# A change to a kernel

A Trainium2 kernel in raw Bass. Each change is traced through the code before it is run; then its result is given, and at the end why.

## The inputs

The reference program's inputs, by name, type and shape:

~~~text
x: float32 [4, 256, 256]
ctx_1024: float32 [4, 256, 128]
pos_1xS: int32 [1, 256]
mask_BxS_ik0: int32 [4, 256]
mask_BxS2_bk0: bool [4, 256]
L0_xattn_W_mem: float32 [256, 128]
L0_xattn_W_gate: float32 [256, 512]
L0_xattn_b_gate: float32 [256]
L0_xattn_norm_w: float32 [256]
L1_xattn_ln_in_w: float32 [256]
L1_xattn_ln_post_attn_w: float32 [256]
L1_xattn_ln_post_cross_w: float32 [256]
L1_xattn_v_qkv: float32 [256, 768]
L1_xattn_l_qkv: float32 [256, 768]
L1_xattn_v_dense: float32 [256, 256]
L1_xattn_l_dense: float32 [256, 256]
L1_xattn_cq_w: float32 [256, 128]
L1_xattn_ckv_w: float32 [128, 256]
L1_xattn_cdense_w: float32 [128, 256]
L1_xattn_v_gate: float32 [256, 688]
L1_xattn_v_up: float32 [256, 688]
L1_xattn_v_down: float32 [688, 256]
L1_xattn_l_gate: float32 [256, 688]
L1_xattn_l_up: float32 [256, 688]
L1_xattn_l_down: float32 [688, 256]
L2_xattn_ln_q_g: float32 [256]
L2_xattn_ln_q_b: float32 [256]
L2_xattn_Wq: float32 [256, 1024]
L2_xattn_Wkv: float32 [128, 2048]
L2_xattn_Wo: float32 [1024, 256]
L2_xattn_attn_gate: float32 [1]
L2_xattn_ln_ff_g: float32 [256]
L2_xattn_ln_ff_b: float32 [256]
L2_xattn_W1: float32 [256, 1024]
L2_xattn_W2: float32 [1024, 256]
L2_xattn_ff_gate: float32 [1]
L3_xattn_W_mem: float32 [256, 128]
L3_xattn_W_gate: float32 [256, 512]
L3_xattn_b_gate: float32 [256]
L3_xattn_norm_w: float32 [256]
~~~

## The kernel

This version passes the check below. Parts that the changes do not touch are left out, as marked.

~~~python
from contextlib import ExitStack
from itertools import chain
import numpy as np
import concourse.bass as bass
from concourse import mybir
F32 = mybir.dt.float32
F32R = mybir.dt.float32r
BF16 = mybir.dt.bfloat16
I32 = mybir.dt.int32
U8 = mybir.dt.uint8
ALU = mybir.AluOpType
ACT = mybir.ActivationFunctionType
AX = mybir.AxisListType
P = 128
BATCH, S, D = 4, 256, 256
# ... lines 16 to 19 left out
ST = S // P
HEADS = 16
HIDDEN = 688
IC = -(-HIDDEN // P)
REST = HIDDEN - (IC - 1) * P
I_PAD = IC * P
INNER = 1024
NC2 = INNER // P
BIG = 2.0 ** 100
SELF, CROSS, LATENT = range(3)
# ... lines 30 to 39 stand in the diff
        at.append(at[-1] + s)
    return at
GM_MEM, GM_GATE, GM_END = columns(D, 2 * DC * D)
(A_VQKV, A_LQKV, A_VDENSE, A_LDENSE, A_CQ, A_CKV, A_CDENSE, A_END) = columns(
    DC * 3 * D, DC * 3 * D, DC * D, DC * D, DC * P, 2 * P, D)
(M_VGATE, M_LGATE, M_VUP, M_LUP, M_END) = columns(*[DC * I_PAD] * 4)
(M_VDOWN, M_LDOWN, M_DOWN_END) = columns(IC * D, (IC - 1) * D)
(Q_WQ, Q_WKV, Q_END) = columns(DC * INNER, 2 * INNER)
(F_WO, F_W1, F_W2, F_END) = columns(NC2 * D, DC * INNER, NC2 * D)
VECTORS = ["L0_xattn_b_gate", "L0_xattn_norm_w", "L1_xattn_ln_in_w", "L1_xattn_ln_post_cross_w",
           "L1_xattn_ln_post_attn_w", "L2_xattn_ln_q_g", "L2_xattn_ln_q_b", "L2_xattn_ln_ff_g",
           "L2_xattn_ln_ff_b", "L3_xattn_b_gate", "L3_xattn_norm_w"]
# ... lines 52 to 59 stand in the diff
(T_COS, T_SIN, T_PLACE, T_END) = columns(ST * P, ST * P, 4 * PLACE_COLS)
(KB_IDENT, KB_CAUSAL, KB_CAUSAL_T, KB_SEL, KB_ONEROW, KB_END) = columns(P, P, P, 8, P)
class Signal:
    def __init__(self, sem, per_pass):
        self.sem, self.per_pass = sem, per_pass
    def at(self, it, k):
        return self.sem, it * self.per_pass + k
class Steps:
    def __init__(self, engine, raised, it):
        self.engine, self.raised, self.it, self.n = engine, raised, it, 0
    def done(self, instruction):
        self.n += 1
        instruction.then_inc(self.raised.sem, 1)
        self.engine.wait_ge(*self.raised.at(self.it, self.n))
def alternate(first, second):
    for _ in first:
# ... lines 76 to 101 left out
def build(nc, x_d, ctx_d, pos_d, expert_d, keep_row_d, keep_col_d, gm_d, l1a_d, l1m_d, l1d_d, l2q_d, l2f_d,
          vec_d, const_d, constb_d, trig_d, out_d):
    with ExitStack() as stack:
        def sb(name, cols, dt=F32):
            return stack.enter_context(nc.sbuf_tensor(name, [P, cols], dt))
        def signal(name, per_pass=1):
            return Signal(stack.enter_context(nc.semaphore(name)), per_pass)
# ... lines 109 to 112 left out
        const = sb("const", K_END)
# ... lines 114 to 118 left out
        weights_in = {n: signal(f"weights_in_{n}") for n in ("gm", "l1a", "l1m", "l1d", "l2q", "l2f")}
        const_in = signal("const_in")
        onehot_ready = signal("onehot_ready")
        trig_done = signal("trig_done")
        trig_ready = signal("trig_ready")
# ... lines 124 to 130 stand in the diff
                def s(name, per_pass=1):
                    return signal(f"{name}_{'AB'[t]}", per_pass)
                def m(name, cols, dt=F32):
                    return sb(f"{name}_{'AB'[t]}", cols, dt)
                self.ps = stack.enter_context(nc.psum_tensor(f"ps_{'AB'[t]}", [P, 4, 512], F32))
                self.x = m("x", DC * S)
                self.ctx = m("ctx", S)
# ... lines 138 to 144 stand in the diff
                self.big2 = m("big2", NC2 * S)
                self.probs = m("probs", 2 * 512)
                self.xn = m("xn", DC * S)
                self.xv = m("xv", DC * S)
                self.xl = m("xl", DC * S)
                self.sq = self.probs[:, 0:DC * S]
                self.rstd = m("rstd", S)
                self.recip = m("recip", 2 * S)
                self.is_v = m("is_v", S)
                self.keep_col = m("keep_col", ST, U8)
                self.keep_row = m("keep_row", S, U8)
                self.key_bias = m("key_bias", ST)
                self.mask_row = m("mask_row", S, BF16)
                self.max = m("max", ST * HEADS)
                self.max_parts = m("max_parts", ST * 32, BF16)
                self.max_rows = m("max_rows", S, BF16)
                self.stat = m("stat", 8)
# ... lines 162 to 170 stand in the diff
                self.gm_scores = s("gm_scores", 2)
                self.gm_max = s("gm_max", 2)
                self.gm_exp = s("gm_exp", 4)
# ... lines 174 to 209 left out
                self.key_lo = s("key_lo", 16)
                self.key_ready = s("key_ready", 48)
                self.scores = s("scores", 48)
                self.max_ready = s("max_ready", 48)
                self.max_split = s("max_split", 4)
                self.max_turned = s("max_turned", 4)
# ... lines 216 to 224 stand in the diff
                self.silu_ready = s("silu_ready", 6)
                self.hidden = s("hidden", 6)
                self.w1_done = s("w1_done", 4)
                self.gelu_ready = s("gelu_ready", 4)
            def unit(self, u, part):
                at = (u % 2) * 2048 + part * 1024
                return self.kz[:, at:at + 1024]
            def x_part(self, i, part, lo=0, hi=S):
                return self.chunk(self.q, 4 * part + i, lo, hi)
            def chunk(self, tile, c, lo=0, hi=S):
                return tile[:, c * S + lo:c * S + hi]
# ... lines 236 to 246 stand in the diff
        def w(tile, at, chunk, lo, hi, width):
            return tile[:, at + chunk * width + lo:at + chunk * width + hi]
        def up_unit(m):
            n = 8 if m < IC - 1 else 4
            return ffn_w[:, 0:M_END].rearrange("p (n i) -> p n i", i=I_PAD)[:, 0:n, m * P:(m + 1) * P]
        def w1_unit(u):
            return ffn_w[:, F_W1:F_W2].rearrange("p (n i) -> p n i", i=INNER)[:, :, u * 512:(u + 1) * 512]
# ... lines 254 to 256 left out
        ident = const[:, K_IDENT:K_IDENT + P]
        ones = const[:, K_ONES:K_ONES + P]
        rot = const[:, K_ROT:K_ROT + P]
        identb = constb[:, KB_IDENT:KB_IDENT + P]
# ... lines 261 to 267 stand in the diff
            for L in lanes:
                sp.sem_inc(L.out_in_dram.sem, 16)
            sp.dma_start(const[:], const_d).then_inc(const_in.sem, 16)
            sp.dma_start(pos_i[:], pos_d.rearrange("a s -> (a s)").partition_broadcast(P))\
                .then_inc(const_in.sem, 16)
            sp.dma_start(lanes[1].big[:, 0:T_END], trig_d).then_inc(const_in.sem, 16)
            sp.dma_start(gm_w[:], gm_d[0]).then_inc(weights_in["gm"].sem, 16)
            with sp.Fori(0, PAIRS) as it:
                for L in lanes:
                    n = it * LANES + L.t
                    sp.dma_start(L.ctx[:], ctx_d[bass.ds(n, 1)].rearrange("a p n -> (a p) n"))\
                        .then_inc(L.inputs_in.sem, 16)
                    sp.dma_start(L.xin[:], x_d[bass.ds(n, 1)].rearrange("a p n -> (a p) n"))\
                        .then_inc(L.inputs_in.sem, 16)
                for L in lanes:
                    n = it * LANES + L.t
                    sp.dma_start(L.expert_i[:],
                                 expert_d[bass.ds(n, 1)].rearrange("a s -> (a s)").partition_broadcast(P))\
                        .then_inc(L.masks_in.sem, 16)
                    sp.dma_start(L.keep_col[:], keep_col_d[bass.ds(n, 1)].bitcast(U8).rearrange("a (p n) -> (a p) n", p=P))\
                        .then_inc(L.masks_in.sem, 16)
                    sp.dma_start(L.keep_row[0:1, :], keep_row_d[bass.ds(n, 1)].bitcast(U8)).then_inc(L.masks_in.sem, 16)
                sp.dma_start(attn_w[:], l1a_d).then_inc(weights_in["l1a"].sem, 16)
                sp.dma_start(ffn_w[:], l1m_d).then_inc(weights_in["l1m"].sem, 16)
# ... lines 292 to 298 stand in the diff
                sp.dma_start(attn_w[:, 0:Q_END], l2q_d).then_inc(weights_in["l2q"].sem, 16)
                for L in lanes:
                    sp.wait_ge(*L.up_done.at(it, IC))
                sp.dma_start(ffn_w[:, 0:F_END], l2f_d).then_inc(weights_in["l2f"].sem, 16)
                for L in lanes:
                    sp.wait_ge(*L.gate_done.at(it, 2))
                sp.dma_start(gm_w[:], gm_d[0]).then_inc(weights_in["gm"].sem, 16)
            sp.wait_ge(weights_in["gm"].sem, 16 + PAIRS * 32)
            for L in lanes:
                sp.wait_ge(L.out_in_dram.sem, 16 + PAIRS * 16)
        @block.gpsimd
        def _(pool):
            def wait(sem, value):
                pool.wait_ge(sem, value)
                pool.sem_inc(pool_waits.sem, 1)
            with pool.Fori(0, PAIRS) as it:
                for L in lanes:
                    nc.gpsimd.memset(L.max_rows[:], 0.0)
# ... lines 317 to 341 stand in the diff
                    for h in range(HEADS):
                        t = h // SHARE[a]
                        if h % (2 * SHARE[a]) == 0:
                            wait(*L.k_saved.at(it, n + t // 2 + 1))
                        if h == 8 and a == SELF:
                            wait(*L.k_stacked.at(it, 4))
                        mask, maxima = own + h % SHARE[a], K_SEL + h
                        nc.gpsimd.tensor_scalar(L.chunk(L.kz, h), L.chunk(L.big, t), const[:, mask:mask + 1],
                                                const[:, maxima:maxima + 1], ALU.mult, ALU.add)\
                            .then_inc(L.key_ready.sem, 1)
                def latent_keys_lo(L, half):
                    wait(*L.scores_t.at(it, 2 * HEADS + 8 * half))
                    for h in range(8):
                        if h % 4 == 0:
                            wait(*L.k2_lo.at(it, 2 * half + h // 4 + 1))
                        nc.gpsimd.tensor_scalar(L.chunk(L.kz, 8 + h), L.chunk(L.big, 4 + h // 2),
                                                const[:, K_HALF + h % 2:K_HALF + h % 2 + 1], None, ALU.mult)\
                            .then_inc(L.key_lo.sem, 1)
# ... lines 360 to 375 stand in the diff
            pe.wait_ge(const_in.sem, 80)
            pe.wait_ge(onehot_ready.sem, 1)
            for half, table in enumerate((T_COS, T_SIN)):
                for c in range(ST):
                    last = mm(lanes[0].half(0, half), lanes[1].big[:, table + c * P:table + (c + 1) * P],
                              lanes[0].chunk(lanes[0].big, c), start=(c == 0), stop=(c == ST - 1))
            last.then_inc(trig_done.sem, 1)
            with pe.Fori(0, PAIRS) as it:
# ... lines 384 to 479 left out
                def stack_queries_and_keys(L, a):
                    n = 1 + (a == CROSS)
                    tiles = HEADS // SHARE[a]
# ... lines 483 to 487 left out
                    for what, (hi, lo) in enumerate(((Q_HI, Q_LO), (K_HI, K_LO))):
                        for t in range(tiles):
                            bank = t // 2 if a == SELF else t // 2 + 2 * (1 - what)
# ... lines 491 to 493 left out
                            if a == SELF and what == 1 and t % 2 == 0:
                                pe.wait_ge(*L.q_ready.at(it, bank + 1))
# ... lines 496 to 501 left out
                def query(L, a, h):
                    tile = h % 8 // 2 if a == LATENT else h // SHARE[a]
                    return lambda lo, hi, part=0: L.chunk(L.q, 4 * part + tile, lo, hi)
                def scores_for_max(L, block, h):
                    a, h0, heads = BLOCKS[block]
                    n0 = a * HEADS + h0
                    if h == 0:
                        if a < LATENT:
                            pe.wait_ge(*L.k_saved.at(it, [4, 6][a]))
                        if a == LATENT:
                            pe.wait_ge(*L.q2_lo.at(it, 2 * block - 2))
                            pe.wait_ge(*L.masks_ready.at(it, 1))
                        else:
                            pe.wait_ge(*L.q_ready.at(it, 4 + 2 * (a == CROSS)))
                    pe.wait_ge(*L.key_ready.at(it, n0 + h + 1))
                    if h >= 4:
                        pe.wait_ge(*L.max_ready.at(it, n0 + h - 3))
                    bank, q = h % 4, query(L, a, h)
                    for qt in range(ST):
                        keys = L.chunk(L.kz, h)
                        last = mm(L.half(bank, qt), q(qt * P, (qt + 1) * P), keys,
                                  start=True, stop=(a == CROSS))
                        if a == SELF:
                            last = mm(L.half(bank, qt, qt * P, (qt + 1) * P), identb,
                                      constb[:, KB_CAUSAL:KB_CAUSAL + P], start=False, stop=True)
                        elif a == LATENT:
                            last = mm(L.half(bank, qt), onerow, L.mask_row[:], start=False, stop=True)
                    last.then_inc(L.scores.sem, 1)
                def turn_max(L, block):
                    a, h0, heads = BLOCKS[block]
                    pe.wait_ge(*L.max_split.at(it, block + 1))
                    pe.wait_ge(*L.max_ready.at(it, a * HEADS + h0 + heads))
                    turned = L.ps[0:32, 3, 0:P].bitcast(BF16)
                    for qt in range(ST):
                        last = nc.tensor.transpose(turned[:, qt * P:(qt + 1) * P],
                                                   L.max_parts[:, qt * 32:(qt + 1) * 32], identb)
                    last.then_inc(L.max_turned.sem, 1)
# ... lines 539 to 553 stand in the diff
                            last = mm(out, keys, q(0, S), start=True, stop=(a == CROSS))
                            if a == SELF:
                                last = mm(L.half(bank, 1 - kt, kt * P, (kt + 1) * P), identb,
                                          constb[:, KB_CAUSAL_T:KB_CAUSAL_T + P], start=False, stop=True)
                            elif a == LATENT:
                                if kt == 1:
                                    pe.wait_ge(*L.key_lo.at(it, h0 + h + 1))
                                mm(out, keys, q(0, S, 1), start=False, stop=False)
                                mm(out, L.chunk(L.kz, 8 + h, kt * P, (kt + 1) * P), q(0, S),
# ... lines 563 to 591 stand in the diff
                    for m in range(DC):
                        i = 0
                        for at, src in ((A_VDENSE, L.xv), (A_LDENSE, L.xl)):
                            if m == 0 and i == DC:
                                pe.wait_ge(*L.split.at(it, 2))
                            for c in range(DC):
                                last = mm(L.half(0, m), w(attn_w, at, c, m * P, (m + 1) * P, D),
                                          L.chunk(src, c), start=(i == 0), stop=(i == 3))
                                i += 1
                    last.then_inc(L.added_done.sem, 1)
                def cross_qkv(L):
                    pe.wait_ge(*L.normed.at(it, 3))
                    for c in range(DC):
                        mm(L.half(0, 0), w(attn_w, A_CQ, c, 0, P, P), L.chunk(L.xn, c),
                           start=(c == 0), stop=(c == DC - 1))
                    mm(L.half(0, 1), attn_w[:, A_CKV:A_CKV + P], L.ctx[:], start=True, stop=True)\
                        .then_inc(L.cross_done.sem, 1)
                    for kt in range(ST):
                        last = mm(L.ps[:, 1, kt * P:(kt + 1) * P], L.ctx[:, kt * P:(kt + 1) * P],
# ... lines 611 to 617 stand in the diff
                    last.then_inc(L.added_done.sem, 1)
                def experts_up(L):
                    pe.wait_ge(*L.x_lo.at(it, 1))
                    for m in range(IC):
# ... lines 622 to 624 left out
                        for half in range(2):
                            if m < IC - 1 or half == 0:
                                last = product(L.half(m % 4, half), lambda part: L.unit(m, part),
# ... lines 628 to 631 left out
                def experts_down(L):
                    if L.t == 0:
                        pe.wait_ge(weights_in["l1d"].sem, it * 16 + 16)
                    for m in range(DC):
                        i = 0
                        for k in range(IC):
# ... lines 638 to 643 left out
                            if m == DC - 1 and k == IC - 1:
                                last.then_inc(L.added_done.sem, 1)
                            yield
                def latent_v(L):
# ... lines 648 to 650 left out
                    for j in range(4):
                        kt, n = j // 2, j % 2
                        mm(L.ps[:, j, :], L.ctx[:, kt * P:(kt + 1) * P],
                           attn_w[:, Q_WKV + INNER + n * 512:Q_WKV + INNER + (n + 1) * 512],
                           start=True, stop=True).then_inc(L.v_done.sem, 1)
                def latent_k(L, half):
                    if half == 0:
                        pe.wait_ge(*L.v_saved.at(it, 4))
                    for m in range(4):
                        last = mm(L.half(m // 2, m % 2),
                                  attn_w[:, Q_WKV + (4 * half + m) * P:Q_WKV + (4 * half + m + 1) * P],
                                  L.ctx[:], start=True, stop=True)
                        if m % 2:
                            last.then_inc(L.k_done.sem, 1)
                def latent_q(L, half):
# ... lines 666 to 672 stand in the diff
                                      w(attn_w, Q_WQ, c, (4 * half + m) * P, (4 * half + m + 1) * P, INNER),
                                      L.chunk(L.xn, c), start=(c == 0), stop=(c == DC - 1))
                        if m % 2:
                            last.then_inc(L.q2_done.sem, 1)
# ... lines 677 to 683 stand in the diff
                                      L.chunk(L.big2, k), start=(k == 0), stop=(k == NC2 - 1))
                    last.then_inc(L.added_done.sem, 1)
                def ffn_up(L):
                    pe.wait_ge(*L.x_lo.at(it, 2))
                    for m in range(NC2):
# ... lines 689 to 692 left out
                        for t, (c, a, b) in enumerate(terms):
                            last = mm(L.half(m // 2, m % 2), L.unit(u, a)[:, c * 512 + at:c * 512 + at + P],
# ... lines 695 to 698 left out
                def ffn_down(L):
                    for m in range(DC):
                        for k in range(NC2):
# ... lines 702 to 705 left out
                            if m == DC - 1 and k == NC2 - 1:
                                last.then_inc(L.added_done.sem, 1)
# ... lines 708 to 812 left out
        def _(act):
            fn = nc.scalar.activation
# ... lines 815 to 817 left out
            fn(tanh_gates[:], vec[:, VEC_GATES:VEC_GATES + 2], ACT.Tanh).then_inc(tanh_ready.sem, 1)
# ... lines 819 to 821 left out
            fn(sin[:], lanes[0].half(0, 1), ACT.Copy).then_inc(trig_ready.sem, 1)
            with act.Fori(0, PAIRS) as it:
# ... lines 824 to 832 left out
                def gm_exp(L, g):
                    act.wait_ge(*L.gm_max.at(it, g + 1))
                    for qt in range(ST):
                        fn(L.chunk(L.big, qt), L.half(2, qt), ACT.Exp, bias=L.stat[:, 2 + qt:3 + qt],
                           scale=D ** -0.5, accum_out=L.stat[:, 4 + qt:5 + qt]).then_inc(L.gm_exp.sem, 1)
                def gm_context_save(L, g):
                    act.wait_ge(*L.gm_context.at(it, g + 1))
                    fn(L.xv[:], L.ps[:, 0, :], ACT.Copy).then_inc(L.gm_context_saved.sem, 1)
# ... lines 841 to 846 left out
                def rstd(L, n):
# ... lines 848 to 852 left out
                    fn(L.rstd[:], L.rstd[:], ACT.Exp, scale=-0.5).then_inc(L.rstd_ready.sem, 1)
                def x_hi(L):
                    act.wait_ge(*L.split.at(it, 3))
                    fn(L.q[:, 0:512], L.xv[:], ACT.Copy)
                    fn(L.q[:, 512:1024], L.xl[:], ACT.Copy).then_inc(L.x_hi.sem, 1)
                def xn_hi(L):
                    act.wait_ge(*L.normed.at(it, 6))
                    fn(L.q[:, 0:512], L.xn[:], ACT.Copy).then_inc(L.x_hi.sem, 1)
                def w1_hi(L, u):
                    act.wait_ge(weights_in["l2f"].sem, it * 16 + 16)
                    act.wait_ge(*L.scores_t.at(it, 3 * HEADS))
# ... lines 864 to 881 left out
                def self_hi(L):
                    act.wait_ge(*L.rotated.at(it, 1))
                    fn(L.parts[:, 0:1024], L.big[:, 1024:2048], ACT.Copy).then_inc(L.hi_ready.sem, 1)
                def cross_hi(L):
                    act.wait_ge(*L.cross_done.at(it, 1))
                    act.wait_ge(*L.scores_t.at(it, HEADS))
                    fn(L.parts[:, 0:512], L.ps[:, 0, :], ACT.Copy).then_inc(L.hi_ready.sem, 1)
                def stacked_queries(L, a):
                    n = 0 if a == SELF else 4
                    if a == CROSS:
                        act.wait_ge(*L.scores_t.at(it, HEADS))
# ... lines 893 to 896 left out
                def stacked_keys(L, a):
                    n = 0 if a == SELF else 4
                    for j in range(HEADS // SHARE[a] // 2):
                        act.wait_ge(*L.k_stacked.at(it, n + j + 1))
                        fn(L.big[:, j * 512:(j + 1) * 512], L.ps[:, j, :], ACT.Copy)\
                            .then_inc(L.k_saved.sem, 1)
                def latent_k_hi(L, half):
                    for j in range(2):
                        act.wait_ge(*L.k_done.at(it, 2 * half + j + 1))
                        if half:
                            act.wait_ge(*L.key_ready.at(it, 40))
                            act.wait_ge(*L.key_lo.at(it, 8))
                        fn(L.big[:, j * 512:(j + 1) * 512].bitcast(F32R), L.ps[:, j, :], ACT.Copy)\
                            .then_inc(L.k_saved.sem, 1)
                def latent_v_save(L):
# ... lines 912 to 919 stand in the diff
                    if half == 0:
                        act.wait_ge(*L.scores_t.at(it, 2 * HEADS))
                    for j in range(2):
                        act.wait_ge(*L.q2_done.at(it, 2 * half + j + 1))
                        fn(L.q[:, j * 512:(j + 1) * 512], L.ps[:, 2 + j, :], ACT.Copy)\
                            .then_inc(L.q2_saved.sem, 1)
                def max_save(L, block):
                    a = BLOCKS[block][0]
                    act.wait_ge(*L.max_turned.at(it, block + 1))
                    turned = L.ps[0:32, 3, 0:P].bitcast(BF16)
                    if a == LATENT:
                        act.wait_ge(*L.rows_cleared.at(it, 1))
                        fn(L.max_rows[0:32, :], turned, ACT.Copy).then_inc(L.max_saved.sem, 2)
                    else:
                        for lo, hi in ((0, 2), (2, HEADS // SHARE[a])):
                            fn(L.q[96:P, lo * S:hi * S].rearrange("p (t s) -> p t s", s=S),
                               turned.unsqueeze(1).to_broadcast([32, hi - lo, S]), ACT.Copy)\
# ... lines 937 to 968 stand in the diff
                        yield
                        if m + 2 < IC:
                            up_hi(L, m + 2)
# ... lines 972 to 975 left out
                        fn(L.probs[0:rows, (m % 2) * 512:(m % 2) * 512 + S], L.half(m % 4, 0)[0:rows],
                           ACT.Silu).then_inc(L.silu_ready.sem, 1)
                        yield
                def gelu(L):
                    for j in range(4):
                        act.wait_ge(*L.w1_done.at(it, j + 1))
                        fn(L.big[:, j * 512:(j + 1) * 512], L.ps[:, j, :], ACT.Gelu)\
# ... lines 983 to 1091 left out
        def _(dve):
            tt = nc.vector.tensor_tensor
# ... lines 1094 to 1104 left out
            with dve.Fori(0, PAIRS) as it:
# ... lines 1106 to 1117 left out
                def gm_max(L, g):
# ... lines 1119 to 1121 left out
                    ts(L.stat[:, 2:4], L.stat[:, 0:2], -D ** -0.5, None, ALU.mult).then_inc(L.gm_max.sem, 1)
# ... lines 1123 to 1128 left out
                def gm_turned_save(L, g):
                    dve.wait_ge(*L.gm_turned.at(it, g + 1))
                    nc.vector.tensor_copy(L.big[:, 512:1024], L.ps[:, 3, :]).then_inc(L.gm_turned_saved.sem, 1)
# ... lines 1132 to 1136 left out
                def square(L, src):
                    step.done(tt(L.sq[:], src[:], src[:], ALU.mult))
                    tt(L.chunk(L.sq, 0), L.chunk(L.sq, 0), L.chunk(L.sq, 1), ALU.add).then_inc(L.sq_ready.sem, 1)
# ... lines 1140 to 1152 left out
                def split(L, n, src):
# ... lines 1154 to 1156 left out
                    tt(L.xl[:], src, L.xv[:], ALU.subtract).then_inc(L.split.sem, 1)
                def x_lo(L):
                    dve.wait_ge(*L.x_hi.at(it, 1))
                    tt(L.q[:, 1024:1536], L.xv[:], L.q[:, 0:512].bitcast(F32), ALU.subtract)
                    tt(L.q[:, 1536:2048], L.xl[:], L.q[:, 512:1024].bitcast(F32), ALU.subtract)\
                        .then_inc(L.x_lo.sem, 1)
                def xn_lo(L):
                    dve.wait_ge(*L.x_hi.at(it, 2))
                    tt(L.q[:, 1024:1536], L.xn[:], L.q[:, 0:512].bitcast(F32), ALU.subtract)\
                        .then_inc(L.x_lo.sem, 1)
                def w1_lo(L, u):
                    dve.wait_ge(*L.w_hi.at(it, IC + u + 1))
                    hi, lo = (L.unit(IC + u, part).rearrange("p (n i) -> p n i", i=512) for part in range(2))
                    tt(lo, w1_unit(u), hi.bitcast(F32), ALU.subtract).then_inc(L.w_lo.sem, 1)
                def up_lo(L, m):
                    dve.wait_ge(*L.w_hi.at(it, m + 1))
                    n = 8 if m < IC - 1 else 4
                    hi, lo = (L.unit(m, part)[:, 0:n * P].rearrange("p (n i) -> p n i", i=P)
                              for part in range(2))
# ... lines 1176 to 1184 stand in the diff
                    dve.wait_ge(*L.qk_saved.at(it, 2))
                    tt(lines(L.big2[:, 0:1024], 4), lines(L.big[:, 0:1024], 4), spread(cos[:], 4), ALU.mult)
                    dve.wait_ge(*L.rot_done.at(it, 1))
                    step.done(tt(lines(L.big2[:, 1024:2048], 4),
                                 L.ps[:, 0:2, :].rearrange("p b (n s) -> p (b n) s", s=S), spread(sin[:], 4),
                                 ALU.mult))
                    last = tt(L.big[:, 1024:2048], L.big2[:, 0:1024], L.big2[:, 1024:2048], ALU.add)
                    last.then_inc(L.rotated.sem, 1)
                    dve.wait_ge(*L.rotated.at(it, 1))
                def self_lo(L):
                    dve.wait_ge(*L.hi_ready.at(it, 1))
                    tt(L.parts[:, 1024:2048], L.big[:, 1024:2048], L.parts[:, 0:1024].bitcast(F32),
                       ALU.subtract).then_inc(L.lo_ready.sem, 1)
                def cross_lo(L):
                    dve.wait_ge(*L.hi_ready.at(it, 2))
                    tt(L.parts[:, 512:1024], L.ps[:, 0, :], L.parts[:, 0:512].bitcast(F32),
                       ALU.subtract).then_inc(L.lo_ready.sem, 1)
                def latent_keys_hi(L, half):
                    dve.wait_ge(*L.scores_t.at(it, 2 * HEADS + 8 * half))
                    for h in range(8):
                        if h % 4 == 0:
                            dve.wait_ge(*L.k_saved.at(it, 6 + 2 * half + h // 4 + 1))
                        ts(L.chunk(L.kz, h), L.chunk(L.big, h // 2), const[:, K_HALF + h % 2:K_HALF + h % 2 + 1],
                           None, ALU.mult).then_inc(L.key_ready.sem, 1)
                def latent_k_lo(L, half):
                    for j in range(2):
                        dve.wait_ge(*L.k_saved.at(it, 6 + 2 * half + j + 1))
                        tt(L.big[:, 1024 + j * 512:1024 + (j + 1) * 512], L.ps[:, j, :],
                           L.big[:, j * 512:(j + 1) * 512], ALU.subtract).then_inc(L.k2_lo.sem, 1)
                def latent_q_lo(L, half):
                    for j in range(2):
                        dve.wait_ge(*L.q2_saved.at(it, 2 * half + j + 1))
                        tt(L.q[:, 1024 + j * 512:1024 + (j + 1) * 512], L.ps[:, 2 + j, :],
# ... lines 1218 to 1227 stand in the diff
                    a, h0, heads = BLOCKS[block]
                    mx = L.max[:, 0:ST * heads].rearrange("p (q h) -> p q h", q=ST)
                    dve.wait_ge(*L.scores.at(it, a * HEADS + h0 + h + 1))
                    if a == SELF:
                        nc.vector.tensor_reduce(mx[:, 0:1, h], L.ps[:, h % 4, 0:P], AX.X, ALU.max)
                        last = nc.vector.tensor_reduce(mx[:, 1:2, h], L.ps[:, h % 4, S:2 * S], AX.X, ALU.max)
                    else:
                        last = nc.vector.tensor_reduce(mx[:, :, h], L.ps[:, h % 4, :].rearrange(
                            "p (q k) -> p q k", q=ST), AX.X, ALU.max)
                    last.then_inc(L.max_ready.sem, 1)
                    if h < heads - 1:
                        return
                    dve.wait_ge(*L.max_ready.at(it, a * HEADS + h0 + heads))
                    parts = L.max_parts[:].rearrange("p (q r) -> p q r", q=ST)[:, :, 0:2 * heads]\
                        .rearrange("p q (n h) -> p q n h", n=2)
                    step.done(nc.vector.tensor_copy(parts[:, :, 0, :], mx))
# ... lines 1244 to 1259 stand in the diff
                    src = L.ps[:, 2:4, 0:S] if n == 2 else L.ps[:, 0, :].rearrange("p (c s) -> p c s", s=S)
                    x = L.x[:].rearrange("p (c s) -> p c s", s=S)
                    if n < 3:
                        last = tt(x, src, x, ALU.add)
                    else:
                        if n == 3:
                            dve.wait_ge(tanh_ready.sem, 1)
                        last = stt(out=x, in0=src, scalar=tanh_gates[:, n - 3:n - 2], in1=x,
                                   op0=ALU.mult, op1=ALU.add)
# ... lines 1269 to 1422 left out
def tables():
# ... lines 1424 to 1429 left out
    const = np.zeros((P, K_END), f)
    const[:, K_IDENT:K_IDENT + P] = np.eye(P)
    const[:, K_ONES:K_ONES + P] = 1.0
    for r in range(P):
        j = r % dim
        const[r + dim // 2 if j < dim // 2 else r - dim // 2, K_ROT + r] = -1.0 if j < dim // 2 else 1.0
    trig = np.zeros((P, T_END), f)
    for at, table in ((T_COS, np.cos(emb)), (T_SIN, np.sin(emb))):
        spread = table[:, rows % dim]
        for c in range(ST):
            trig[:, at + c * P:at + (c + 1) * P] = spread[c * P:(c + 1) * P]
    used = rows[:96]
    const[used, K_OWN16 + used % 32 // 16] = 1.0
    const[used, K_OWN8 + used % 32 // 8] = 1.0
    for h in range(HEADS):
# ... lines 1445 to 1450 stand in the diff
    b[:, KB_IDENT:KB_IDENT + P] = np.eye(P)
    for j in range(4):
        for i, one in enumerate(PLACE_BLOCKS):
# ... lines 1454 to 1460 left out
    return const, (b.view(np.uint32) >> 16).astype(np.uint16), trig
def kernel(**inputs):
# ... lines 1463 to 1474 left out
        at = (IC - 1) * P + 64
# ... lines 1476 to 1481 left out
    const, constb, trig = tables()
# ... lines 1483 to 1515 left out
~~~

## The check

Each version is built for the chip and then run in the instruction-level simulator with its race detector on. The run must end, and the outputs must be finite and agree with the reference within bounds. A version can fail by a data race, a semaphore race, a deadlock, NaN or inf, wrong values, a read of memory that it has not written, or a refusal by the build. The simulator fills memory that was never written with NaN and refuses most reads of bytes that still belong to an earlier tile.

## Change 1, to the kernel above

~~~diff
--- before.py
+++ after.py
@@ -30,10 +30,19 @@
 BLOCKS = [(SELF, 0, 16), (CROSS, 0, 16), (LATENT, 0, 8), (LATENT, 8, 8)]
 HEAD_DIM = [16, 8, 64]
 SCALE = [16 ** -0.5, 8 ** -0.5, 64 ** -0.5]
-GROUP = [4, 8, 1]
 SHARE = [2, 4]
-V_PAD = 56
-VROW = V_PAD + HEADS * P
+GROUP = [8, 16, 2]
+TILES = [4, 4, 2]
+TILE = [32, 32, 64]
+V_AT = [0, ST * 512, 2 * ST * 512]
+V_ROW = [512, 512, INNER]
+V_END = V_AT[LATENT] + ST * INNER
+def head_order(a, h0, heads):
+    order = []
+    for g in range(h0, h0 + heads, GROUP[a]):
+        turns = GROUP[a] // TILES[a]
+        order += [g + turns * j + i for i in range(turns) for j in range(TILES[a])]
+    return order
 def columns(*sizes):
     at = [0]
     for s in sizes:
@@ -52,8 +61,8 @@
 VEC = {n: DC * i for i, n in enumerate(VECTORS)}
 VEC_GATES = DC * len(VECTORS)
 VEC_END = VEC_GATES + 2
-(K_IDENT, K_ONES, K_ROT, K_OWN16, K_OWN8, K_SEL, K_HALF, K_IOTA, K_EPS, K_END) = columns(
-    P, P, P, 2, 4, HEADS, 2, 1, 2)
+(K_IDENT, K_ONES, K_ROT, K_OWN16, K_OWN8, K_SEL, K_HALF, K_IOTA, K_EPS, K_SUM16, K_SUM8, K_END) = columns(
+    P, P, P, 2, 4, HEADS, 2, 1, 2, 48, 56)
 PLACE_BLOCKS = "110010100"
 PLACE_COLS = 32 * len(PLACE_BLOCKS)
 Q_HI, Q_LO, K_HI, K_LO = (PLACE_BLOCKS.index(x) for x in ("1010", "0100", "1100", "0010"))
@@ -124,7 +133,7 @@
         tanh_ready = signal("tanh_ready")
         pool_waits = signal("pool_waits")
         vec_step = signal("vec_step", 74)
-        act_step = signal("act_step", 58)
+        act_step = signal("act_step", 36)
         class Lane:
             def __init__(self, t):
                 self.t = t
@@ -138,7 +147,7 @@
                 self.kz = m("kz", HEADS * S, F32R)
                 self.parts = self.kz[:, 8 * S:16 * S]
                 self.q = m("q", NC2 * S, F32R)
-                self.v = m("v", ST * VROW)
+                self.v = m("v", V_END)
                 self.xin = self.v[:, 0:DC * S]
                 self.expert_i = self.v[:, DC * S:DC * S + S].bitcast(I32)
                 self.big = m("big", NC2 * S)
@@ -162,9 +171,8 @@
                 self.inputs_in = s("inputs_in")
                 self.masks_in = s("masks_in")
                 self.out_in_dram = s("out_in_dram", 16)
-                self.v_cleared = s("v_cleared", 2)
+                self.v_cleared = s("v_cleared")
                 self.rows_cleared = s("rows_cleared")
-                self.v_resized = s("v_resized", 2)
                 self.masks_ready = s("masks_ready")
                 self.mem_done = s("mem_done", 4)
                 self.mem_saved = s("mem_saved", 4)
@@ -216,9 +224,9 @@
                 self.max_saved = s("max_saved", 8)
                 self.scores_t = s("scores_t", 48)
                 self.probs_ready = s("probs_ready", 48)
-                self.pv_done = s("pv_done", 48)
-                self.recip_ready = s("recip_ready", 22)
-                self.head_out = s("head_out", 22)
+                self.pv_done = s("pv_done", 16)
+                self.recip_ready = s("recip_ready", 11)
+                self.head_out = s("head_out", 11)
                 self.added_done = s("added_done", 5)
                 self.added = s("added", 5)
                 self.up_done = s("up_done", 6)
@@ -236,11 +244,22 @@
             def half(self, bank, h, lo=0, hi=S):
                 return self.ps[:, bank, h * S + lo:h * S + hi]
             def values(self, a, h, kt):
-                at = kt * VROW + V_PAD + h * P - HEAD_DIM[a] * (h % GROUP[a])
-                return self.v[:, at:at + P]
-            def slots(self, kt, lo, width):
-                at = kt * VROW + V_PAD
-                return self.v[:, at:at + HEADS * P].rearrange("p (h c) -> p h c", c=P)[:, :, lo:lo + width]
+                at = V_AT[a] + kt * V_ROW[a] + h * TILE[a]
+                if a < LATENT:
+                    at -= HEAD_DIM[a] * (h % (TILE[a] // HEAD_DIM[a]))
+                return self.v[:, at:at + TILE[a]]
+            def slots(self, a, kt):
+                at = V_AT[a] + kt * V_ROW[a]
+                return self.v[:, at:at + V_ROW[a]].rearrange("p (h c) -> p h c", c=TILE[a])[:, :, 0:HEAD_DIM[a]]
+            def weights(self, a, i):
+                turn, j = i // TILES[a] % 2, i % TILES[a]
+                if a == LATENT:
+                    return self.big[:, (2 * turn + j) * 512:(2 * turn + j + 1) * 512]
+                if turn == 0:
+                    return self.big[:, j * 512:(j + 1) * 512]
+                if j < 2:
+                    return self.probs[:, j * 512:(j + 1) * 512]
+                return self.big2[:, j * 512:(j + 1) * 512]
         lanes = A, B = [Lane(t) for t in range(LANES)]
         pos_i = lanes[0].xv[:, 0:S].bitcast(I32)
         down_w = lanes[1].v
@@ -261,7 +280,12 @@
         onerow = constb[:, KB_ONEROW:KB_ONEROW + P]
         def sel(h):
             return constb[:, KB_SEL + h:KB_SEL + h + 1].to_broadcast([P, P])
-        GROUP_BASE = [0, 4, 6]
+        def sums(a, h):
+            n = TILE[a] // HEAD_DIM[a]
+            at = [K_SUM16 + 16, K_SUM8 + 24, K_ONES][a] - (HEAD_DIM[a] * (h % n) if a < LATENT else 0)
+            return const[:, at:at + TILE[a]]
+        GROUP_BASE = [0, 2, 3]
+        BLOCK_BASE = [0, 4, 8, 12]
         block = stack.enter_context(nc.Block())
         @block.sync
         def _(sp):
@@ -292,7 +316,7 @@
                 for L in lanes:
                     sp.wait_ge(*L.gate_done.at(it, 1))
                 sp.dma_start(gm_w[:], gm_d[1]).then_inc(weights_in["gm"].sem, 16)
-                sp.wait_ge(*lanes[1].pv_done.at(it, 2 * HEADS))
+                sp.wait_ge(*lanes[1].pv_done.at(it, BLOCK_BASE[2]))
                 sp.dma_start(down_w[:, 0:M_DOWN_END], l1d_d).then_inc(weights_in["l1d"].sem, 16)
                 for L in lanes:
                     sp.wait_ge(*L.added_done.at(it, 2))
@@ -317,25 +341,7 @@
                     nc.gpsimd.memset(L.mask_row[:], 0.0).then_inc(L.rows_cleared.sem, 1)
                 for L in lanes:
                     wait(*L.sq_ready.at(it, 1))
-                    nc.gpsimd.memset(L.v[:], 0.0).then_inc(L.v_cleared.sem, 1)
-                    wait(*L.v_cleared.at(it, 1))
-                    for kt in range(ST):
-                        last = nc.gpsimd.memset(L.slots(kt, 64, HEAD_DIM[SELF]), 1.0)
-                    last.then_inc(L.v_cleared.sem, 1)
-                def resize_for_cross(L):
-                    wait(*L.pv_done.at(it, HEADS))
-                    for kt in range(ST):
-                        nc.gpsimd.memset(L.slots(kt, 8, 8), 0.0)
-                        last = nc.gpsimd.memset(L.slots(kt, 72, 8), 0.0)
-                    last.then_inc(L.v_resized.sem, 1)
-                def resize_for_latent(L):
-                    wait(*L.pv_done.at(it, 2 * HEADS))
-                    if L.t == 1:
-                        for M in lanes:
-                            wait(*M.added_done.at(it, 3))
-                    for kt in range(ST):
-                        last = nc.gpsimd.memset(L.slots(kt, 64, HEAD_DIM[LATENT]), 1.0)
-                    last.then_inc(L.v_resized.sem, 1)
+                    nc.gpsimd.memset(L.v[:, 0:V_AT[LATENT]], 0.0).then_inc(L.v_cleared.sem, 1)
                 def stacked_keys(L, a):
                     n = 0 if a == SELF else 4
                     own = K_OWN16 if a == SELF else K_OWN8
@@ -360,16 +366,13 @@
                 stacked_keys(A, SELF)
                 stacked_keys(B, SELF)
                 for L in lanes:
-                    resize_for_cross(L)
                     stacked_keys(L, CROSS)
-                resize_for_latent(A)
                 latent_keys_lo(A, 0)
-                resize_for_latent(B)
                 latent_keys_lo(B, 0)
                 latent_keys_lo(A, 1)
                 latent_keys_lo(B, 1)
                 for L in lanes:
-                    wait(*L.pv_done.at(it, 3 * HEADS))
+                    wait(*L.pv_done.at(it, 16))
         @block.tensor
         def _(pe):
             mm = nc.tensor.matmul
@@ -539,15 +542,17 @@
                 def attend(L, block):
                     a, h0, heads = BLOCKS[block]
                     n0 = a * HEADS + h0
-                    def scores(h):
-                        n = n0 + h
-                        if h == 0:
+                    tiles = TILES[a]
+                    order = head_order(a, h0, heads)
+                    def scores(i):
+                        n, h = n0 + i, order[i] - h0
+                        if i == 0:
                             pe.wait_ge(*L.max_saved.at(it, 2 * block + (2 if a == LATENT else 1)))
-                        if a < LATENT and h == 2 * SHARE[a]:
+                        if a < LATENT and i == 2:
                             pe.wait_ge(*L.max_saved.at(it, 2 * block + 2))
-                        if h >= 2:
+                        if i >= 2:
                             pe.wait_ge(*L.probs_ready.at(it, n - 1))
-                        bank, q = h % 2, query(L, a, h)
+                        bank, q = i % 2, query(L, a, h)
                         for kt in (1, 0):
                             out = L.half(bank, 1 - kt)
                             keys = L.chunk(L.kz, h, kt * P, (kt + 1) * P)
@@ -563,29 +568,32 @@
                                    start=False, stop=False)
                                 last = mm(out, sel(h), L.max_rows[:], start=False, stop=True)
                         last.then_inc(L.scores_t.sem, 1)
-                    def weigh(h):
-                        n = n0 + h
-                        g = (h0 + h) // GROUP[a]
-                        if h % GROUP[a] == 0 and (g >= 2):
+                    def weigh(b):
+                        g = order[b * tiles] // GROUP[a]
+                        turns = GROUP[a] // tiles
+                        first, final = b % turns == 0, b % turns == turns - 1
+                        if first and g >= 2:
                             pe.wait_ge(*L.head_out.at(it, GROUP_BASE[a] + g - 1))
-                        pe.wait_ge(*L.probs_ready.at(it, n + 1))
-                        if h == 0:
+                        pe.wait_ge(*L.probs_ready.at(it, n0 + (b + 1) * tiles))
+                        if b == 0:
                             pe.wait_ge(*L.v_saved.at(it, [1, 2, 6][a]))
-                            if a > SELF:
-                                pe.wait_ge(*L.v_resized.at(it, a))
-                        for kt in range(ST):
-                            lo = kt * P if a == SELF else 0
-                            at = (h % 2) * 512 + (1 - kt) * S
-                            last = mm(L.ps[:, 2 + g % 2, lo:S], L.values(a, h0 + h, kt),
-                                      L.probs[:, at + lo:at + S],
-                                      start=(h % GROUP[a] == 0 and kt == 0),
-                                      stop=(h % GROUP[a] == GROUP[a] - 1 and kt == ST - 1))
+                        for part in range(2):
+                            for kt in range(ST):
+                                lo = kt * P if a == SELF else 0
+                                for j in range(tiles):
+                                    h = order[b * tiles + j]
+                                    at = (1 - kt) * S
+                                    out = L.ps[j * TILE[a]:(j + 1) * TILE[a], 2 + g % 2, part * S + lo:(part + 1) * S]
+                                    last = mm(out, sums(a, h) if part else L.values(a, h, kt),
+                                              L.weights(a, b * tiles + j)[:, at + lo:at + S],
+                                              start=(first and part == 0 and kt == 0),
+                                              stop=(final and part == 1 and kt == ST - 1), skip_group_check=True)
                         last.then_inc(L.pv_done.sem, 1)
-                    for h in range(heads + 1):
-                        if h < heads:
-                            scores(h)
-                        if h >= 1:
-                            weigh(h - 1)
+                    for step in range(heads + 2):
+                        if step < heads:
+                            scores(step)
+                        if step > tiles and (step - 1) % tiles == 0:
+                            weigh((step - 1) // tiles - 1)
                         yield
                 def self_dense(L):
                     pe.wait_ge(*L.split_v.at(it, 2))
@@ -611,7 +619,7 @@
                                   attn_w[:, A_CKV + P:A_CKV + 2 * P], start=True, stop=True)
                     last.then_inc(L.v_done.sem, 1)
                 def cross_dense(L):
-                    pe.wait_ge(*L.head_out.at(it, GROUP_BASE[CROSS] + 2))
+                    pe.wait_ge(*L.head_out.at(it, GROUP_BASE[CROSS] + 1))
                     for m in range(DC):
                         last = mm(L.half(0, m), attn_w[:, A_CDENSE + m * P:A_CDENSE + (m + 1) * P],
                                   L.chunk(L.big2, 0), start=True, stop=True)
@@ -666,7 +674,7 @@
                     if half == 0:
                         pe.wait_ge(*L.normed.at(it, 5))
                     else:
-                        pe.wait_ge(*L.head_out.at(it, GROUP_BASE[LATENT] + 8))
+                        pe.wait_ge(*L.head_out.at(it, GROUP_BASE[LATENT] + 4))
                     for m in range(4):
                         for c in range(DC):
                             last = mm(L.half(2 + m // 2, m % 2),
@@ -677,7 +685,7 @@
                 def latent_dense(L):
                     if L.t == 0:
                         pe.wait_ge(weights_in["l2f"].sem, it * 16 + 16)
-                    pe.wait_ge(*L.head_out.at(it, GROUP_BASE[LATENT] + HEADS))
+                    pe.wait_ge(*L.head_out.at(it, GROUP_BASE[LATENT] + 8))
                     for m in range(DC):
                         for k in range(NC2):
                             last = mm(L.half(0, m), w(ffn_w, F_WO, k, m * P, (m + 1) * P, D),
@@ -912,8 +920,7 @@
                     for j in range(4):
                         kt, n = j // 2, j % 2
                         act.wait_ge(*L.v_done.at(it, 3 + j))
-                        act.wait_ge(*L.v_resized.at(it, 2))
-                        fn(L.slots(kt, 0, 64)[:, n * 8:n * 8 + 8, :],
+                        fn(L.slots(LATENT, kt)[:, n * 8:n * 8 + 8, :],
                            L.ps[:, j, :].rearrange("p (h d) -> p h d", h=8), ACT.Copy)\
                             .then_inc(L.v_saved.sem, 1)
                 def latent_q_hi(L, half):
@@ -937,32 +944,33 @@
                                 .then_inc(L.max_saved.sem, 1)
                 def probabilities(L, block):
                     a, h0, heads = BLOCKS[block]
-                    def exps(h):
-                        n = a * HEADS + h0 + h
+                    tiles = TILES[a]
+                    def exps(i):
+                        n, b = a * HEADS + h0 + i, i // tiles
                         act.wait_ge(*L.scores_t.at(it, n + 1))
-                        if h >= 2:
-                            act.wait_ge(*L.pv_done.at(it, n - 1))
-                        dst = L.probs[:, (h % 2) * 512:(h % 2 + 1) * 512]
+                        if i % tiles == 0 and b >= 2:
+                            act.wait_ge(*L.pv_done.at(it, BLOCK_BASE[block] + b - 1))
+                        dst = L.weights(a, i)
                         if a == LATENT:
                             for kt in range(ST):
-                                last = fn(dst[:, (1 - kt) * S:(2 - kt) * S], L.half(h % 2, 1 - kt), ACT.Exp,
+                                last = fn(dst[:, (1 - kt) * S:(2 - kt) * S], L.half(i % 2, 1 - kt), ACT.Exp,
                                           bias=L.key_bias[:, kt:kt + 1], scale=SCALE[a])
                         else:
                             lo = P if a == SELF else 0
-                            last = fn(dst[:, lo:512], L.ps[:, h % 2, lo:512], ACT.Exp, scale=SCALE[a])
+                            last = fn(dst[:, lo:512], L.ps[:, i % 2, lo:512], ACT.Exp, scale=SCALE[a])
                         last.then_inc(L.probs_ready.sem, 1)
                     def reciprocals(g):
-                        r = L.recip[0:64, (g % 2) * S:(g % 2 + 1) * S]
-                        act.wait_ge(*L.pv_done.at(it, a * HEADS + (g + 1) * GROUP[a]))
+                        r = L.chunk(L.recip, g % 2)
+                        act.wait_ge(*L.pv_done.at(it, BLOCK_BASE[block] + (g + 1) * GROUP[a] // tiles - h0 // tiles))
                         if g >= 2:
                             act.wait_ge(*L.head_out.at(it, GROUP_BASE[a] + g - 1))
-                        step.done(fn(r, L.ps[64:P, 2 + g % 2, 0:S], ACT.Ln))
+                        step.done(fn(r, L.half(2 + g % 2, 1), ACT.Ln))
                         fn(r, r, ACT.Exp, scale=-1.0).then_inc(L.recip_ready.sem, 1)
-                    for h in range(heads + 1):
-                        if h < heads:
-                            exps(h)
-                        if h >= 1 and h % GROUP[a] == 0:
-                            reciprocals((h0 + h) // GROUP[a] - 1)
+                    for i in range(heads + 2):
+                        if i < heads:
+                            exps(i)
+                        if i > 1 and (i - 1) % GROUP[a] == 0:
+                            reciprocals((h0 + i - 1) // GROUP[a] - 1)
                         yield
                 def silu(L):
                     for m in range(IC):
@@ -1176,9 +1184,9 @@
                     tt(lo, up_unit(m), hi.bitcast(F32), ALU.subtract).then_inc(L.w_lo.sem, 1)
                 def self_values(L):
                     dve.wait_ge(*L.v_done.at(it, 1))
-                    dve.wait_ge(*L.v_cleared.at(it, 2))
+                    dve.wait_ge(*L.v_cleared.at(it, 1))
                     for kt in range(ST):
-                        last = nc.vector.tensor_copy(L.slots(kt, 0, HEAD_DIM[SELF]), L.half(3, kt).rearrange(
+                        last = nc.vector.tensor_copy(L.slots(SELF, kt), L.half(3, kt).rearrange(
                             "p (h d) -> p h d", h=HEADS))
                     last.then_inc(L.v_saved.sem, 1)
                 def rotate(L):
@@ -1218,10 +1226,9 @@
                            L.q[:, j * 512:(j + 1) * 512].bitcast(F32), ALU.subtract).then_inc(L.q2_lo.sem, 1)
                 def cross_values(L):
                     dve.wait_ge(*L.v_done.at(it, 2))
-                    dve.wait_ge(*L.pv_done.at(it, HEADS))
                     for kt in range(ST):
                         last = nc.vector.tensor_copy(
-                            L.slots(kt, 0, HEAD_DIM[CROSS]),
+                            L.slots(CROSS, kt),
                             L.ps[:, 1, kt * P:(kt + 1) * P].rearrange("p (h d) -> p h d", h=HEADS))
                     last.then_inc(L.v_saved.sem, 1)
                 def maxima(L, block, h):
@@ -1244,16 +1251,15 @@
                     tt(parts[:, :, 1, :], mx, parts[:, :, 0, :], ALU.subtract).then_inc(L.max_split.sem, 1)
                 def head_outputs(L, block):
                     a, h0, heads = BLOCKS[block]
-                    for h in range(heads + 1):
-                        if h >= 1 and h % GROUP[a] == 0:
-                            g = (h0 + h) // GROUP[a] - 1
+                    for i in range(heads + 2):
+                        if i > 1 and (i - 1) % GROUP[a] == 0:
+                            g = (h0 + i - 1) // GROUP[a] - 1
                             dve.wait_ge(*L.recip_ready.at(it, GROUP_BASE[a] + g + 1))
-                            lo = 64 * (g % 2)
-                            tt(L.big2[lo:lo + 64, (g // 2) * S:(g // 2 + 1) * S], L.ps[0:64, 2 + g % 2, 0:S],
-                               L.recip[0:64, (g % 2) * S:(g % 2 + 1) * S], ALU.mult).then_inc(L.head_out.sem, 1)
+                            tt(L.chunk(L.big2, g), L.half(2 + g % 2, 0), L.chunk(L.recip, g % 2), ALU.mult)\
+                                .then_inc(L.head_out.sem, 1)
                         yield
                 def split_context(L):
-                    dve.wait_ge(*L.head_out.at(it, 4))
+                    dve.wait_ge(*L.head_out.at(it, 2))
                     split(L, 2, L.big2[:, 0:512])
                 def add(L, n):
                     dve.wait_ge(*L.added_done.at(it, n + 1))
@@ -1445,6 +1451,8 @@
         const[96 + h, K_SEL + h] = const[112 + h, K_SEL + h] = -1.0
     const[rows, K_HALF + rows // 64] = 1.0
     const[:, K_IOTA] = rows
+    const[:, K_SUM16 + 16:K_SUM16 + 32] = 1.0
+    const[:, K_SUM8 + 24:K_SUM8 + 32] = 1.0
     const[:, K_EPS] = 1e-6
     const[:, K_EPS + 1] = 1e-5
     b = np.zeros((P, KB_END), f)
~~~

### Trace

1. Hunks in order.
 - Head tables: `GROUP`, `TILES`, `TILE`, `V_AT`, `V_ROW`, `head_order`.
 - Const columns: `K_SUM16` (48) and `K_SUM8` (56) added.
 - `act_step` goes from 58 to 36; `v` is `V_END` wide.
 - `v_resized` is gone; `v_cleared` has 1 per pass, `pv_done` 16, `recip_ready` and `head_out` 11.
 - `values` and `slots` address `v` anew, and the new `weights` places probabilities in `big`, `probs` and `big2`.
 - `sums`, `GROUP_BASE`, `BLOCK_BASE` are new or renumbered.
 - The sync wait before the `down_w` load becomes `pv_done` 8.
 - Pool: one memset of `v[:, 0:2048]`; the resize functions go.
 - PE `attend`: order, batches, four or two column tiles, denominators beside values in banks 2 and 3.
 - `cross_dense`, `latent_q`, `latent_dense`: new `head_out` counts.
 - ACT: `latent_v_save`, `exps`, `reciprocals`. DVE: value copies and `head_outputs`.
 - `tables` fills the ones.

2. Sizes and counts. `V_END` = 2048 + 2*1024 = 4096 columns, below the former 2*(56+2048) = 4208. The const growth is 104 columns, 416 bytes. `act_step` loses one step per removed reciprocal: 2*(22-11) = 22, and 58-22 = 36. Groups are 16/8 = 2, 16/16 = 1 and 16/2 = 8, total 11. Batches are 4+4+4+4 = 16. All agree.

3. Do values and sums land on the right rows? SELF order is 0,2,4,6,1,3,5,7. Tile j holds heads 2j and 2j+1. For h=1, `at` = 32-16 = 16, so the columns are 16 zeros and then the value; the sum slice starts at `K_SUM16`, with ones at 16:32. CROSS h=5 has `at` = 160-8 = 152, value at offset 8, sum start 16, ones at offset 8. LATENT needs no padding: 64 of 64 columns are written. The cleared range ends at 2048, and `latent_v_save` fills the rest. The mapping is correct.

4. Can the flags harm the sums? The start is on part 0, kt 0, for each j. Those outputs sit in separate quadrants (SELF j=3 at partitions 96:128). The Trainium skill's PSUM page says the clear covers the bank on the written quadrants, so part 1's first write in the same quadrant finds clear bits and overwrites. Its kt=1 then adds on columns 384:512 for SELF. Starts at 0/32/64/96 are the column positions the array takes. No fault.

5. Does the pipeline block? SELF steps run 0..17, and `weigh` runs at 5, 9, 13 and 17. Step 9 on ACT issues `exps(9)`, then `reciprocals(0)`, which waits `pv_done` 2. PE reaches `weigh(1)` after `scores(9)`, needing `probs_ready` 8, already raised. LATENT `weigh` runs at 3, 5, 7, 9. `weigh(2)` has g=2 and needs `head_out` base+1; DVE supplies that from `recip_ready` base+1, which needs only `weigh(0)`. For block 3, g=4: 12 + 5 - 4 = 13, its first batch. No cycle in these lines.

6. Query readiness under the new order. For SELF i=0,1 are heads 0 and 2, tiles 0 and 1, covered by the first `max_saved`; i=2 is head 4, and `if a < LATENT and i == 2` waits for the second. CROSS i=1 is head 4, tile 1. Closed by that line.

7. Removed waits. `resize_for_latent` held lane B until both lanes' `added_done` 3, which kept LATENT data off `down_w` (0:2816 of B's `v`). `latent_v_save` writes `v[:, 2048:]` after `v_done`, raised by PE matmuls; the PE matmuls run in order, but the PE schedule and `latent_v`'s opening waits are left out, so nothing more is claimed. `cross_values` writes 1024:2048, disjoint from SELF's 0:1024.

8. Is `big` free when SELF and CROSS `exps` write it? The pool reads `big` for `key_ready`. `max_saved` comes after `turn_max`, which waits for `max_ready` of all 16 heads, each after `scores` and its `key_ready`. All 16 pool reads precede `scores_t` 1. `big2[:, 1024:2048]` does not meet `chunk(big2, 0..1)`, the head outputs. SELF and CROSS are closed.

9. Is `big` free when LATENT `exps` write it? `weights` gives `big[:, (2*turn+j)*512:...]`: i=0 writes 0:512, i=1 512:1024, i=2 1024:1536, i=3 1536:2048. The high halves 0:1024 are read by `latent_keys_hi`, and all eight `key_ready` precede the maxima. The low halves 1024:2048 are read by the pool: `L.chunk(L.big, 4 + h // 2)`, so h=2,3 read 1280:1536, h=4,5 read 1536:1792, h=6,7 read 1792:2048. These raise `key_lo`, not `key_ready`, and of the two `scores_for_max` waits only for `key_ready`.

10. What does `exps(2)` wait for? `act.wait_ge(*L.scores_t.at(it, n + 1))` with n=34, so 35. The `pv_done` wait is skipped since b=1. `scores(2)` waits `pe.wait_ge(*L.key_lo.at(it, h0 + h + 1))`, h=2, so 3. Three pool instructions are then complete; the fourth, h=3, reading 1280:1536, need not have started. ACT writes 1024:1536. `exps(3)` is worse: it has `key_lo` 4 behind it and overwrites 1536:2048, the source of h=4..7. Head 4's key would then be built from probabilities.

11. Could something else order it? ACT's `key_lo` 8 wait is in `latent_k_hi` under `if half:`, and it guards the next half's key write; `exps` and `probabilities` carry none. Could the other lane supply it? The pool issues A's eight before B's, so if PE alternates lanes, a PE wait on B's `key_lo` would order A's reads. B's reads have no such follower: after `latent_keys_lo(B, 0)` the pool goes on to `latent_keys_lo(A, 1)`, which needs `scores_t` 40 of A and later `k2_lo` 3. PE consumes that `key_lo` only in A's block 3. The printed lines give B no edge. ACT and GpSimd run independent queues, so only a semaphore could order them. The suspicion stands.

12. Forecast. Steps 2 to 6 and 8 close, and step 7's residue rests on unseen lines. The fault is the LATENT probability write over `big[:, 1024:2048]` without ordering against the pool's low-key reads. A happens-before detector should report it however the timing falls; wrong values would follow only if the pool were late. A data race is expected first.

Verdict before the run: it fails with a data race (chance of passing: 10 in 100).

### Result

The version failed with a data race.

~~~text
RaceCondition: Single-core race (core 0)
WRITE(big_A) without proper synchronization with prior op READ(big_A) which is Pool instruction #79, but this WRITE is only synchronized with Pool instructions through #78.
Prior Instruction I-290 :  PL TensorScalarPtr out=[dt.float32r@kz_A_set+2816:[[4096, 128], [1, 256]]] in=[dt.float32@big_A_set+1280:[[2048, 128], [1, 256]], dt.float32@const_set+407:[[515, 128], [1, 1]]] op0=AluOpType.mult reverse0=False op1=AluOpType.bypass reverse1=False apply_transpose=False is_tensor_scalar_addr=False is_scalar_tensor_tensor=False is_tensor_tensor_scan=False negate_second_output=False  update:S[key_lo_A]++1
Current Instruction I-3719 : ACT Activation wait:S[scores_t_A]>=R[Activation_tmp_3716] out=[dt.float32@big_A_set+1280:[[2048, 128], [1, 256]]] in=[dt.float32@ps_A_set+256:[[2048, 128], [1, 256]], dt.float32@key_bias_A_set:[[2, 128], [1, 1]], 0.125, 0] func=ActivationFunctionType.Exp 
~~~

## Trying a fix

Steps 9 to 11 found it. Pool #79 is h=3: `kz_A` at 2816 is chunk 11, read from `big_A` at 1280. I-3719 is the LATENT Exp writing there behind only #78. ACT must wait until all eight `key_lo` of the block are raised.

~~~diff
--- before.py
+++ after.py
@@ -949,4 +949,6 @@
                         n, b = a * HEADS + h0 + i, i // tiles
                         act.wait_ge(*L.scores_t.at(it, n + 1))
+                        if a == LATENT and i == 0:
+                            act.wait_ge(*L.key_lo.at(it, h0 + heads))
                         if i % tiles == 0 and b >= 2:
                             act.wait_ge(*L.pv_done.at(it, BLOCK_BASE[block] + b - 1))
~~~

Counts 8 and 16 place every low-key read of the block, in either lane, before its first LATENT Exp; through `k2_lo` they also cover the DVE reads of `big[:, 0:1024]`. The pool's eight keys need no probability of their block, so no wait cycle appears. The remaining risk is a second fault hidden so far, most likely around lane B's `v`, where step 7 leaned on left-out lines. A pass is more likely than not. Chance of passing: 80 in 100.

The patched version passed the check.

The run confirms that the patch cures the race; the patched version was not run on a chip. It orders more than needed: `exps(0)` and `exps(1)` write outside `big[:, 1024:2048]`, so a wait at `i == tiles` would keep their overlap with the pool. `exps(1)` writes `big[:, 512:1024]`, which the second instruction of `latent_k_lo` reads; its `scores_t` count has only the first `k2_lo` of the half behind it through `key_lo`. The narrower wait would leave that pair to the left-out schedule, although the first run reported no race on it. "All eight" is needed from `exps(3)`; `exps(2)` needs 4. `k2_lo` covers the reads of `latent_k_lo`; those of `latent_keys_hi` raise `key_ready`. The one hunk was tested alone.

## Why change 1 failed

The deciding rule is that an engine's write must be synchronized with another engine's earlier reads of the same bytes. The Trainium skill's architecture page agrees: engines run in parallel and order only through semaphores. In the earlier kernel the LATENT probabilities went to `L.probs`, so nothing in `probabilities` wrote `big`. A chip could be harmed if the pool lags, since later keys would be built from probabilities (not run).

The trace in hindsight. Steps 9 and 10 decided it, and both hold. Step 11's doubt about lane A rested on the left-out PE schedule ("if PE alternates lanes"); the message names lane A, so no such ordering covered that read. Its claim about lane B stays unreported by these runs. Step 7's residue, LATENT values over `down_w` columns 2048:2816, also rested on left-out waits; the patched version has the same lines and the check found no race there, which shows the simulator's view only.

To carry over. When a change moves a result into a buffer that another engine still reads in pieces, compare the count each reader has reached when the writer starts with the count that covers its reads of the bytes being written. A consumer's per-head wait proves only the heads so far.
